# A change to a kernel

A Trainium2 kernel in raw Bass. Each change is traced through the code before it is run; then its result is given, and at the end why.

## The inputs

From the reference program:

~~~python
kernel_name = 'mk_macaron_d1_jaxref_r8_9536fc'
_drawn_inputs = setup_inputs
def setup_inputs(seed: int=0):
    np.random.seed(seed)
    _w = jnp.asarray
    def _L0_attn_setup():
        import jax, jax.numpy as jnp
        import numpy as np
        B, T, D, S = (8, 512, 256, 128)
        def _layernorm(x, gamma, beta, eps=1e-05):
            mu = jnp.mean(x, axis=-1, keepdims=True)
            var = jnp.var(x, axis=-1, keepdims=True)
            return (x - mu) * jax.lax.rsqrt(var + eps) * gamma + beta
        key = jax.random.key(seed)
        ks = jax.random.split(key, 9)
        sd = 0.02
        return {'x': jax.random.normal(ks[0], (B, T, D), dtype=jnp.float32), 'gamma': jnp.ones((D,), dtype=jnp.float32), 'beta': jnp.zeros((D,), dtype=jnp.float32), 'W_in': jax.random.normal(ks[1], (D, 3 * S), dtype=jnp.float32) * sd, 'b_in': jnp.zeros((3 * S,), dtype=jnp.float32), 'W_out': jax.random.normal(ks[2], (S, D), dtype=jnp.float32) * sd, 'b_out': jnp.zeros((D,), dtype=jnp.float32), 'W_skip': jax.random.normal(ks[3], (D, D), dtype=jnp.float32) * sd, 'b_skip': jnp.zeros((D,), dtype=jnp.float32)}
    _L0_attn_in = _L0_attn_setup()
    def _L0_ffn_setup():
        import jax, jax.numpy as jnp
        import numpy as np
        import math
        N_EMBD = 256
        N_HEAD = 16
        HEAD_DIM = N_EMBD // N_HEAD
        B, T = (2, 256)
        key = jax.random.key(seed)
        k1, k2, k3 = jax.random.split(key, 3)
        x = jax.random.normal(k1, (B, T, N_EMBD), dtype=jnp.float32)
        W_gate = jax.random.normal(k2, (N_HEAD, N_EMBD), dtype=jnp.float32) * 0.02
        W_qkv = jax.random.normal(k3, (3 * N_EMBD, N_EMBD), dtype=jnp.float32) * 0.02
        return {'x': x, 'W_gate': W_gate, 'W_qkv': W_qkv}
    _L0_ffn_in = _L0_ffn_setup()
    _d = {'L0_attn_x': _L0_attn_in['x'], 'L0_attn_gamma': _L0_attn_in['gamma'], 'L0_attn_beta': _L0_attn_in['beta'], 'L0_attn_W_in': _L0_attn_in['W_in'], 'L0_attn_b_in': _L0_attn_in['b_in'], 'L0_attn_W_out': _L0_attn_in['W_out'], 'L0_attn_b_out': _L0_attn_in['b_out'], 'L0_attn_W_skip': _L0_attn_in['W_skip'], 'L0_attn_b_skip': _L0_attn_in['b_skip'], 'L0_ffn_W_gate': _L0_ffn_in['W_gate'], 'L0_ffn_W_qkv': _L0_ffn_in['W_qkv']}
    _x0 = _d['L0_attn_x']
    _d['L0_attn_x'] = jax.random.normal(jax.random.fold_in(jax.random.key(seed), 1), (1, 2048, 256), dtype=_x0.dtype)
    del _x0
    return _d
def setup_inputs(seed=0):
    import zlib
    import numpy as np
    out = dict(_drawn_inputs(seed))
    spreads = {'L0_attn_gamma': (1.0, 0.6),
     'L0_attn_beta': (0.0, 0.8),
     'L0_attn_b_in': (0.0, 0.8),
     'L0_attn_b_out': (0.0, 0.1),
     'L0_attn_b_skip': (0.0, 0.1)}
    factors = {'L0_attn_W_in': 3.771,
     'L0_attn_W_out': 3.696,
     'L0_ffn_W_gate': 4.967,
     'L0_ffn_W_qkv': 4.142}
    for name, (base, spread) in spreads.items():
        noise = np.random.default_rng([zlib.crc32(name.encode()), seed]).standard_normal(out[name].shape)
        drawn = base * np.exp(spread * noise) if base else spread * noise
        out[name] = jnp.asarray(drawn.astype(out[name].dtype))
    for name, factor in factors.items():
        out[name] = (out[name] * factor).astype(out[name].dtype)
    return out
~~~

## The kernel

This version passes the check below. Parts that the changes do not touch are left out, as marked.

~~~python
import concourse.bass as bass
from concourse import mybir
from contextlib import ExitStack
T = 2048
D = 256
H = 16
HD = D // H
S = 128
P = 128
EPS = 1e-5
NT = T // P
QW = 512
NCH = T // QW
TC = QW // P
GH = 4
NG = H // GH
NU = NCH * NG
UW = GH * QW
DC = D // P
VW = 32
LAG = 2
RING = 3
TAIL = 3
SCALE = 1.0 / HD ** 0.5
NEG = -1e30
Q_PART = (0, 0, 1, 1, 2, 0)
K_PART = (0, 1, 0, 1, 0, 2)
KQ = HD * len(Q_PART)
KM = KQ + 2
def key_tiles(c):
    return TC * (c + 1)
def slots(c):
    return 2 * key_tiles(c)
def max_banks(c):
    return GH * TC * c + 1 + 2 * GH + GH // 2
def before(of, c):
    return NG * sum(of(i) for i in range(c))
KT_ALL, SLOT_ALL, MB_ALL = (before(f, NCH) for f in (key_tiles, slots, max_banks))
def max_pieces(c):
    banks = []
    for hh in range(GH):
        for i in range(TC):
            for cc in range(c):
                banks.append([(hh, i, cc * QW, QW, 0, cc)])
    k0 = c * QW
    banks.append([(hh, 0, k0, P, P * hh, c) for hh in range(GH)])
    for hh in range(GH):
        banks.append([(hh, 2, k0, 3 * P, 0, c)])
        banks.append([(hh, 3, k0, 4 * P, 0, c)])
        if hh % 2:
            banks.append([(h, 1, k0, 2 * P, 2 * P * (h % 2), c) for h in (hh - 1, hh)])
    assert len(banks) == max_banks(c)
    return banks
def spread(steps, fills, tail):
    out, total, done, put = [], sum(s[2] for s in steps), 0, 0
    n = max(0, fills - tail)
    for s in steps:
        out.append(s)
        done += s[2]
        while put < n and put < n * done / total:
            out.append(("max", put, 0))
            put += 1
    while put < fills:
        out.append(("max", put, 0))
        put += 1
    return out
def unit_steps(c, mc, with_row):
    steps = []
    n = key_tiles(c)
    for j in range(n):
        w = QW - P * (j if j < TC else 0)
        steps.append(("qk", (j, 0), 2 * w))
        steps.append(("qk", (j, 1), 2 * w))
        if j:
            steps.append(("pv", j - 1, 4 * w))
        if j == 1 and with_row:
            steps.append(("row", None, 0))
    steps.append(("pv", n - 1, 4 * P))
    return spread(steps, 0 if mc is None else max_banks(mc), TAIL)
def ring(steps):
    return [a if kind == "max" else kind for kind, a, _ in steps if kind in ("max", "row")]
def key_tile(c, j):
    return (TC * c + j, j) if j < TC else (j - TC, 0)
def ahead(l, c, hf):
    if hf == 0:
        return l, c, LAG
    if c < NCH - 1:
        return l, c + 1, 0
    return (l + 1, 0, 0) if l == 0 else None
def pair_steps(l, c, hf, last):
    nxt = ahead(l, c, hf)
    return unit_steps(c, nxt and nxt[1], not last)
def pairs():
    return [(2 * NCH * l + 2 * c + hf, l, c, hf) for l in range(2) for c in range(NCH) for hf in range(2)]
def side_work():
    side = {b: [] for b in range(4 * NCH)}
    side[0] = [("norm", 0, 0), ("turn", 0, 0), ("norm", 0, 1), ("heads", 0, 0), ("turn", 0, 1),
               ("keys", 0, 0), ("heads", 0, 1), ("norm", 0, 2), ("keys", 0, 1)]
    side[1] += [("turn", 0, 2), ("heads", 0, 2), ("norm", 0, 3)]
    side[2] += [("keys", 0, 2)]
    side[3] += [("turn", 0, 3), ("heads", 0, 3)]
    side[3] += [("norms", 0, 0)]
    side[4] += [("keys", 0, 3)]
    for c in range(NCH):
        at = side[2 * c + 4]
        at += [("turns", 0, c)]
        if c:
            at += [("turn", 1, c - 1)]
        at += [("gates", 0, c)]
        if c < NCH - 1:
            at += [("norms", 0, c + 1)]
        if c:
            at += [("heads", 1, c - 1)]
        at += [("branch", 0, c), ("norm", 1, c)]
        if c:
            side[2 * c + 5] += [("keys", 1, c - 1)]
    last = NCH - 1
    side[2 * last + 6] += [("turn", 1, last), ("heads", 1, last)]
    side[2 * last + 7] += [("keys", 1, last)]
    return side
SIDE = side_work()
ORDER = [s for b in sorted(SIDE) for s in SIDE[b]]
def norm_number(l, c):
    n = 0
    for kind, ll, cc in ORDER:
        if kind == "norm":
            if (ll, cc) == (l, c):
                return n
            n += 1
        elif kind == "norms":
            n += 2
    raise ValueError(l, c)
def branch_number(c):
    n = 0
    for kind, _, cc in ORDER:
        if kind == "norms":
            if cc == c:
                return n
            n += 2
        n += kind == "norm"
    raise ValueError(c)
def macaron_block(nc, x, gamma, beta, w_in, b_in, w_out, b_out, w_skip, b_skip, w_gate, w_qkv, out):
    f32, bf16 = mybir.dt.float32, mybir.dt.bfloat16
    ALU, ACT, AX = mybir.AluOpType, mybir.ActivationFunctionType, mybir.AxisListType.X
    q_scratch = nc.dram_tensor("q_scratch", (2 * NCH, 3, DC, P, QW), bf16, kind="Internal").ap()
    ctx = ExitStack()
    with ctx:
        def sb(name, shape, dt=f32):
            return ctx.enter_context(nc.sbuf_tensor(name, shape, dt))
        def pb(name, shape, dt=f32):
            return ctx.enter_context(nc.psum_tensor(name, shape, dt))
        def sem(name):
            return ctx.enter_context(nc.semaphore(name))
        x_sb = sb("x_sb", [P, NT, D])
# ... lines 155 to 167 left out
        ident = sb("ident", [P, P])
# ... lines 169 to 204 left out
        o_sb = sb("o_sb", [P, QW])
        rec = sb("rec", [P, GH * TC])
        y_att = sb("y_att", [P, GH * TC, HD])
# ... lines 208 to 218 left out
        ps_o = pb("ps_o", [P, QW])
        ps_m = ps_x[2]
        ps_ob = ps_o[:, 0:QW // 2].bitcast(bf16)
        def as_rows(bank):
            return bank[0:2 * GH * TC, 0:P // 2].bitcast(bf16)
# ... lines 224 to 267 left out
        s_oe = sem("s_oe")
        s_ot = sem("s_ot")
        s_rc = sem("s_rc")
        s_ya = sem("s_ya")
        s_xa = sem("s_xa")
# ... lines 273 to 286 left out
        def bands(c):
            return x_sb[:, TC * c:TC * c + TC, :]
        @block.sync
        def _(sp):
            for c in range(NCH):
                sp.dma_start(bands(c), x[0, c * QW:(c + 1) * QW, :].rearrange("(t p) d -> p t d", p=P))\
                    .then_inc(s_xld[c], 16)
            sp.dma_start(w_in_sb[:, :, :], w_in.rearrange("(a p) e -> p a e", p=P)).then_inc(s_wld[1], 16)
            sp.dma_start(w_skip_sb[:, :, :], w_skip.rearrange("(a p) e -> p a e", p=P)).then_inc(s_wld[1], 16)
            sp.dma_start(w_out_sb[:, :], w_out).then_inc(s_wld[1], 16)
            sp.dma_start(gamma_c[:, :], gamma.rearrange("(a p) -> p a", p=P),
                         allow_slow_non_contiguous=True).then_inc(s_wld[2], 16)
            sp.dma_start(beta_c[:, :], beta.rearrange("(a p) -> p a", p=P),
                         allow_slow_non_contiguous=True).then_inc(s_wld[2], 16)
            sp.dma_start(b_in_c[:, :], b_in.rearrange("(a p) -> p a", p=P),
                         allow_slow_non_contiguous=True).then_inc(s_wld[2], 16)
            sp.dma_start(b_out_r[:, :], b_out.partition_broadcast(P)).then_inc(s_wld[3], 16)
            sp.dma_start(b_skip_r[:, :], b_skip.partition_broadcast(P)).then_inc(s_wld[3], 16)
            def heads(l, c):
                n = NCH * l + c
                sp.wait_ge(s_q3, 2 * n + 2)
                sp.dma_start(q_scratch[n].rearrange("a b p t -> p a b t"), q_part[:, :, :, :])\
                    .then_inc(s_qw, 16)
                sp.wait_ge(s_qw, 16 * (n + 1))
                for r, part in enumerate(Q_PART):
                    for b in range(DC):
                        w = UW * NG // DC
                        o = c * UW * NG + b * w
                        sp.dma_start(
                            q_t[HD * r:HD * r + HD, o:o + w].rearrange("p (h t) -> p h t", t=QW),
                            q_scratch[n, part, b].rearrange("(h d) t -> d h t", d=HD),
                        ).then_inc(s_qt[r], 16)
            def rows_of_maxima(l, v):
                sp.wait_ge(s_mr, v + (NU * l + 1))
                sp.dma_start(q_t[KQ:KM, bass.ds(v * UW, UW)], m_row[:, :]).then_inc(s_md, 16)
            for b, l, c, hf in pairs():
                for kind, ll, cc in SIDE[b]:
                    if kind == "heads":
                        heads(ll, cc)
                if b == 0:
                    rows_of_maxima(0, 0)
                v = NG * c + 2 * hf + 1
                rows_of_maxima(l, v)
                if v + 1 < NU:
                    rows_of_maxima(l, v + 1)
                elif l == 0:
                    rows_of_maxima(1, 0)
                if l == 1 and hf == 1:
                    sp.wait_ge(s_xa, 1 + NU + NG * (c + 1))
                    sp.dma_start(out[0, c * QW:(c + 1) * QW, :].rearrange("(t p) d -> p t d", p=P),
                                 bands(c)).then_inc(s_out, 16)
            sp.wait_ge(s_out, 16 * NCH)
        @block.gpsimd
        def _(pool):
            g = nc.gpsimd
            n_own = [0]
            def own(ins):
                n_own[0] += 1
                ins.then_inc(s_pch, 1)
                pool.wait_ge(s_pch, n_own[0])
            pool.sem_inc(s_xa, 1)
            pool.sem_inc(s_md, 16)
# ... lines 349 to 360 left out
            own(g.memset(v_l[:, :, :, :], 0.0))
            g.memset(v_l[:, :, :, HD:HD + 1], 2.0).then_inc(s_const, 1)
            pool.wait_ge(s_wld[2], 48)
            own(g.tensor_scalar(b_half[:, :], b_in_c[:, 0:1], 0.5, None, ALU.mult))
            pool.wait_ge(s_wld[3], 32)
            g.tensor_tensor(b_sum[:, :], b_out_r[:, :], b_skip_r[:, :], op=ALU.add).then_inc(s_bsum, 1)
            pool.wait_ge(s_const, 1)
            pool.wait_ge(s_bsum, 1)
            def rstd_of(k):
                pool.wait_ge(s_var, k + 1)
                own(g.tensor_scalar(var[:, :], mv[:, :, 1], EPS, None, ALU.add))
                g.tensor_tensor(rstd[:, :], var[:, :], half[:, :], op=ALU.pow).then_inc(s_std, 1)
            def heads(l, c):
                n = NCH * l + c
                for b in range(DC):
                    pool.wait_ge(s_q2, 2 * n + b + 1)
                    g.tensor_tensor(q_part[:, 2, b, :], q_rest[:, b, :], q_part[:, 1, b, :],
                                    op=ALU.subtract).then_inc(s_q3, 1)
                pool.wait_ge(s_k1, n + 1)
                g.tensor_tensor(k_rest[:, :, :], kv[:, :, 0:HD], k_rows[:, :, 0:HD], op=ALU.subtract)\
                    .then_inc(s_kr, 1)
                pool.wait_ge(s_kr, n + 1)
                pool.wait_ge(s_k2, n + 1)
                g.tensor_tensor(k_rows[:, :, KQ - HD:KQ], k_rest[:, :, :], k_rows[:, :, HD:2 * HD],
                                op=ALU.subtract).then_inc(s_krow, 1)
            def unit(l, c, hf, it):
                un = NU * l + NG * c + 2 * hf + it
                for j in range(TC):
                    for hp in range(2):
                        pool.wait_ge(s_exp, it * slots(c) + (SLOT_ALL * l + before(slots, c) + 2 * hf * slots(c)
                                                             + 2 * j + hp + 3))
                        g.tensor_tensor(pace[:, 2 * j + hp:2 * j + hp + 1], half[:, 0:1], half[:, 0:1], op=ALU.add)
                        pr = probs[:, j % 2, 2 * hp:2 * hp + 2, P * j:P * j + P]
                        g.affine_select(out=pr, in_=pr, compare_op=ALU.is_ge, fill=0.0, base=0,
                                        pattern=[[0, 2], [1, P]], channel_multiplier=-1).then_inc(s_msk, 1)
                pool.wait_ge(s_ya, un + 2)
                xs = x_sb[:, TC * c:TC * c + TC, bass.ds(it * GH * HD + 2 * hf * GH * HD, GH * HD)]
                g.tensor_tensor(xs, xs, y_att[:, :, :].rearrange("p (i h) d -> p i (h d)", h=GH),
                                op=ALU.add).then_inc(s_xa, 1)
            def norm(l, c):
                rstd_of(norm_number(l, c))
            def norms(l, c):
                k = branch_number(c)
                rstd_of(k)
                rstd_of(k + 1)
            def turns(l, c):
                pool.wait_ge(s_ln, branch_number(c) + 1)
                g.tensor_tensor(bands(c), bands(c), b_sum[:, :].unsqueeze(1).to_broadcast([P, TC, D]),
                                op=ALU.add).then_inc(s_xb, 1)
            def gates(l, c):
                pool.wait_ge(s_al, c + 1)
                if c:
                    pool.wait_ge(s_h, c)
                g.tensor_scalar(keep[:, :], th[:, :], -0.5, 0.5, ALU.mult, ALU.add)
                g.tensor_scalar(alpha[:, :], th[:, :], 0.5, 0.5, ALU.mult, ALU.add).then_inc(s_kp, 1)
                pool.wait_ge(s_h, c + 1)
                pool.wait_ge(s_tc, c + 1)
                if c:
                    pool.wait_ge(s_rp, 2 * c)
                g.tensor_tensor(y_rec[:, :], hst[:, c % 2, :], tc_sb[:, :], op=ALU.mult).then_inc(s_yr, 1)
            work = {"norm": norm, "norms": norms, "turns": turns, "heads": heads, "gates": gates}
            for b, l, c, hf in pairs():
                for kind, ll, cc in SIDE[b]:
                    if kind in work:
                        work[kind](ll, cc)
                with pool.Fori(0, 2) as it:
                    unit(l, c, hf, it)
        @block.scalar
        def _(act):
            a = nc.scalar
            act.sem_inc(s_exp, 2)
            act.sem_inc(s_oe, 1)
            act.dma_start(wqkv_n[:, :, :], w_qkv.rearrange("(r p) d -> p r d", p=P)).then_inc(s_wld[0], 16)
            act.dma_start(wg_n[:, :], w_gate).then_inc(s_wld[0], 16)
            for r in range(6):
                act.wait_ge(s_wt, r + 1)
# ... lines 437 to 441 left out
            def turn(l, c):
                k = norm_number(l, c)
                n = NCH * l + c
                act.wait_ge(s_tp, k + 1)
                if n:
                    act.wait_ge(s_qp, 2 * n)
                a.activation(ut[:, 0, :], ps_s[0][:, 0, :], ACT.Copy).then_inc(s_ta, 1)
            def heads(l, c):
                n = NCH * l + c
                act.wait_ge(s_gd, n + 1)
                a.activation(ge[:, :, :], gd[:, :, :], ACT.Exp).then_inc(s_ge, 1)
# ... lines 453 to 469 left out
            def keys(l, c):
                act.wait_ge(s_ktp, NCH * l + c + 1)
                a.activation(k_tl[:, l, c * QW:(c + 1) * QW], ps_ob, ACT.Copy).then_inc(s_kt, 1)
            def row(l, v, bank):
                act.wait_ge(s_mt, v + (NU * l + 2))
                act.wait_ge(s_md, 16 * v + (16 * NU * l + 16))
                a.activation(m_row[:, :], as_rows(bank), ACT.Copy).then_inc(s_mr, 1)
            def unit(l, c, hf, it, with_row):
                s0 = SLOT_ALL * l + before(slots, c) + 2 * hf * slots(c)
                k0 = KT_ALL * l + before(key_tiles, c) + 2 * hf * key_tiles(c)
                uses = ring(pair_steps(l, c, hf, not with_row))
                for j in range(key_tiles(c)):
                    i = key_tile(c, j)[1]
                    for hp in range(2):
                        act.wait_ge(s_qk, it * slots(c) + (s0 + 2 * j + hp + 1))
                        if hp == 0:
                            act.wait_ge(s_pv, it * key_tiles(c) + (k0 + j + 1))
                        a.activation(probs[:, j % 2, 2 * hp:2 * hp + 2, P * i:QW],
                                     ps_s[hp][:, :, P * i:QW], ACT.Exp, scale=SCALE).then_inc(s_exp, 1)
                    if j == 2 and with_row:
                        row(l, it + (NG * c + 2 * hf + 1), ps_x[uses.index("row") % RING])
                act.wait_ge(s_pv, it * key_tiles(c) + (k0 + key_tiles(c) + 2))
                a.activation(o_sb[:, :], ps_o[:, :], ACT.Copy).then_inc(s_oe, 1)
            def turns(l, c):
                k = branch_number(c)
                act.wait_ge(s_tp, k + 1)
                if c:
                    act.wait_ge(s_rp, 2 * c)
                a.activation(g_xt[:, 0, :], ps_s[0][:, 0, :], ACT.Copy).then_inc(s_ta, 1)
                act.wait_ge(s_tp, k + 2)
                if c == 0:
                    act.wait_ge(s_wld[2], 48)
                else:
                    act.wait_ge(s_gp, 3 * c)
                a.activation(u2t[:, 0, :], ps_s[1][:, 0, :], ACT.Identity, scale=gamma_c[:, 0:1],
                             bias=beta_c[:, 0:1]).then_inc(s_ta, 1)
            def gates(l, c):
                act.wait_ge(s_gp, 3 * c + 1)
                if c:
                    act.wait_ge(s_kp, c)
                else:
                    act.wait_ge(s_bsum, 1)
                a.activation(th[:, :], ps_x[0][:, :], ACT.Tanh, bias=b_half[:, 0:1], scale=0.5)\
                    .then_inc(s_al, 1)
                act.wait_ge(s_gp, 3 * c + 3)
                if c:
                    act.wait_ge(s_yr, c)
                a.activation(tc_sb[:, :], ps_m[:, :], ACT.Tanh, bias=b_in_c[:, 2:3]).then_inc(s_tc, 1)
# ... lines 518 to 531 left out
        def _(dve):
# ... lines 533 to 536 left out
            def own(ins):
                n_own[0] += 1
                ins.then_inc(s_dch, 1)
                dve.wait_ge(s_dch, n_own[0])
# ... lines 541 to 553 left out
            def norm(l, c):
                n = NCH * l + c
                if l == 0:
                    dve.wait_ge(s_xld[c], 16)
                else:
                    dve.wait_ge(s_x2, 2 * c + 2)
                if n:
                    dve.wait_ge(s_tp, norm_number(*divmod(n - 1, NCH)) + 1)
                layer_norm(norm_number(l, c), bands(c), u)
            def turn(l, c):
                n = NCH * l + c
                dve.wait_ge(s_tp, norm_number(l, c) + 1)
                if n:
                    dve.wait_ge(s_qp, 2 * n)
                v_.tensor_copy(ut[:, 1, :], ps_s[0][:, 1, :]).then_inc(s_tb, 1)
            def heads(l, c):
# ... lines 570 to 588 left out
                for t in range(TC):
                    m = TC * n + t
                    dve.wait_ge(s_kvp, m + 1)
                    w = pick[:, t, :, :].rearrange("p a h -> p (a h)")
                    v_.tensor_tensor(prod[:, :].rearrange("p (g d) -> p g d", d=HD),
                                     ps_x[t % 2][:, :].rearrange("p (g d) -> p g d", d=HD),
                                     w.unsqueeze(2).to_broadcast([P, 2 * H, HD]), op=ALU.mult)\
                        .then_inc(s_kvr, 1)
                    dve.wait_ge(s_kvr, m + 1)
                    last = v_.tensor_reduce(kv[:, t, :].rearrange("p (a d) -> p a d", a=2),
                                            prod[:, :].rearrange("p (a h d) -> p a d h", a=2, h=H),
                                            axis=AX, op=ALU.add)
                    if t < TC - 1:
                        own(last)
                    else:
                        last.then_inc(s_kv, 1)
                        dve.wait_ge(s_kv, n + 1)
                    if t % 2 == 0:
                        b = t // 2
                        dve.wait_ge(s_q1, 2 * n + b + 1)
                        if n:
                            dve.wait_ge(s_q3, 2 * n)
                        v_.tensor_tensor(q_rest[:, b, :], ps_s[1][:, b, :], q_part[:, 0, b, :],
                                         op=ALU.subtract).then_inc(s_qr, 1)
            mxp_h = mxp[:, :, :].rearrange("p (h i) c -> p h i c", h=GH)
            def maxima(l, mc, mg0, it, uses):
                b0 = MB_ALL * l + before(max_banks, mc) + mg0 * max_banks(mc)
                for r, n in enumerate(uses):
                    if n == "row":
                        continue
                    dve.wait_ge(s_xmm, it * max_banks(mc) + (b0 + n + 1))
                    hh, i, _, w, _, piece = max_pieces(mc)[n][0]
                    heads = len(max_pieces(mc)[n])
                    v_.tensor_reduce(mxp_h[:, hh:hh + heads, i, piece],
                                     ps_x[r % RING][:, 0:heads * w].rearrange("p (h k) -> p h k", k=w),
                                     axis=AX, op=ALU.max).then_inc(s_xrd, 1)
            def join(l, mc, mg0, it):
                nv = NU * l + NG * mc + mg0
                b0 = MB_ALL * l + before(max_banks, mc) + mg0 * max_banks(mc)
                dve.wait_ge(s_xrd, it * max_banks(mc) + (b0 + max_banks(mc) + 2))
                v_.tensor_reduce(mxf[:, :], mxp[:, :, 0:mc + 1], axis=AX, op=ALU.max).then_inc(s_c1, 1)
                dve.wait_ge(s_c1, it + (nv + 1))
                dve.wait_ge(s_mt, it + (nv + 1))
                v_.tensor_copy(mx2[:, 0:GH * TC], mxf[:, :]).then_inc(s_c2, 1)
                dve.wait_ge(s_c2, it + (nv + 1))
                v_.tensor_tensor(mx2[:, GH * TC:], mxf[:, :], mx2[:, 0:GH * TC], op=ALU.subtract)\
                    .then_inc(s_mx, 1)
                dve.wait_ge(s_mx, it + (nv + 1))
            def unit(l, c, hf, it, last):
                un = NU * l + NG * c + 2 * hf
                nxt = ahead(l, c, hf)
                if nxt:
                    maxima(*nxt, it, ring(pair_steps(l, c, hf, last)))
                    join(*nxt, it)
                dve.wait_ge(s_ot, it + (un + 1))
                o = ps_o[:, :].rearrange("p (g e) -> p g e", e=VW)
                v_.reciprocal(rec[:, :], o[:, :, HD]).then_inc(s_rc, 1)
                dve.wait_ge(s_rc, it + (un + 1))
                dve.wait_ge(s_xa, it + (un + 1))
                v_.tensor_tensor(y_att[:, :, :], o[:, :, 0:HD],
                                 rec[:, :].unsqueeze(2).to_broadcast([P, GH * TC, HD]), op=ALU.mult)\
                    .then_inc(s_ya, 1)
                dve.wait_ge(s_ya, it + (un + 2))
            def norms(l, c):
                k = branch_number(c)
                dve.wait_ge(s_xa, 1 + NG * (c + 1))
                if c:
                    dve.wait_ge(s_tp, branch_number(c - 1) + 2)
                layer_norm(k, bands(c), u1)
                layer_norm(k + 1, u1, u2)
            def turns(l, c):
                k = branch_number(c)
                dve.wait_ge(s_tp, k + 1)
                if c:
                    dve.wait_ge(s_rp, 2 * c)
                v_.tensor_copy(g_xt[:, 1, :], ps_s[0][:, 1, :]).then_inc(s_tb, 1)
                dve.wait_ge(s_tp, k + 2)
                if c == 0:
                    dve.wait_ge(s_wld[2], 48)
                else:
                    dve.wait_ge(s_gp, 3 * c)
                v_.tensor_scalar(u2t[:, 1, :], ps_s[1][:, 1, :], gamma_c[:, 1:2], beta_c[:, 1:2],
                                 ALU.mult, ALU.add).then_inc(s_tb, 1)
            def gates(l, c):
                dve.wait_ge(s_kp, c + 1)
                dve.wait_ge(s_gp, 3 * c + 2)
                v_.scalar_tensor_tensor(inp[:, :], ps_x[1][:, :], b_in_c[:, 1:2], alpha[:, :],
                                        ALU.add, ALU.mult).then_inc(s_in, 1)
                dve.wait_ge(s_in, c + 1)
                h0 = hst[:, (c - 1) % 2, QW - 1:QW] if c else 0.0
                if c:
                    dve.wait_ge(s_yr, c)
                v_.tensor_tensor_scan(hst[:, c % 2, :], keep[:, :], inp[:, :], h0, ALU.mult, ALU.add)\
                    .then_inc(s_h, 1)
                dve.wait_ge(s_h, c + 1)
            def branch(l, c):
                dve.wait_ge(s_xb, c + 1)
                for i in range(2):
                    dve.wait_ge(s_rp, 2 * c + i + 1)
                    xs = x_sb[:, TC * c + 2 * i:TC * c + 2 * i + 2, :].rearrange("p t d -> p (t d)")
                    v_.tensor_tensor(xs, ps_s[0][:, i, :], xs, op=ALU.add).then_inc(s_x2, 1)
            work = {"norm": norm, "turn": turn, "heads": heads, "norms": norms, "turns": turns,
                    "gates": gates, "branch": branch}
            for b, l, c, hf in pairs():
                for kind, ll, cc in SIDE[b]:
                    if kind in work:
                        work[kind](ll, cc)
                if b == 0:
                    for g0 in range(LAG):
                        maxima(0, 0, g0, 0, range(max_banks(0)))
                        join(0, 0, g0, 0)
                if ahead(l, c, hf):
                    with dve.Fori(0, 2) as it:
                        unit(l, c, hf, it, False)
                else:
                    unit(l, c, hf, 0, False)
                    unit(l, c, hf, 1, True)
        @block.tensor
        def _(pe):
            mm, tr = nc.tensor.matmul, nc.tensor.transpose
            pe.sem_inc(s_pv, 2)
            pe.sem_inc(s_mt, 1)
            pe.wait_ge(s_const, 1)
            pe.wait_ge(s_wld[0], 32)
            for r in range(6):
                if r >= 2:
                    pe.wait_ge(s_wte, r - 1)
                for dc in range(DC):
                    last = tr(ps_s[r % 2][:, dc, 0:P], wqkv_n[:, r, dc * P:(dc + 1) * P], ident[:, :])
                last.then_inc(s_wt, 1)
            for dc in range(DC):
                last = tr(ps_x[0][:, dc * H:(dc + 1) * H], wg_n[:, dc * P:(dc + 1) * P], ident[0:H, 0:H])
            last.then_inc(s_wt, 1)
            pe.wait_ge(s_wte, 7)
            def transpose_rows(k, src, dst):
                pe.wait_ge(s_ln, k + 1)
                if k:
                    pe.wait_ge(s_ta, k)
                    pe.wait_ge(s_tb, k)
                for dc in range(DC):
                    for t in range(TC):
                        last = tr(dst[:, dc, t * P:(t + 1) * P], src[:, t, dc * P:(dc + 1) * P], ident[:, :])
                last.then_inc(s_tp, 1)
            def turn(l, c):
                transpose_rows(norm_number(l, c), u, ps_s[0])
# ... lines 734 to 761 left out
            def keys(l, c):
                n = NCH * l + c
                pe.wait_ge(s_krow, n + 1)
                if n:
                    pe.wait_ge(s_kt, n)
                for t in range(TC):
                    last = tr(ps_ob[:, t * P:(t + 1) * P], k_rows[:, t, :], ident_b[:, :])
                last.then_inc(s_ktp, 1)
            def max_bank(l, mc, mg0, it, n, bank):
                k_t = k_tl[:, l, :]
                for hh, i, key, w, col, piece in max_pieces(mc)[n]:
                    diag = piece == mc
                    q0 = it * UW + ((NG * mc + mg0) * UW + hh * QW + i * P)
                    last = mm(bank[:, col:col + w], q_t[0:KQ, bass.ds(q0, P)], k_t[0:KQ, key:key + w],
                              start=True, stop=not diag)
                    if diag:
                        last = mm(bank[:, col + w - P:col + w], ident_b[:, :], mask_qk[:, :],
                                  start=False, stop=True)
                last.then_inc(s_xmm, 1)
            def unit(l, c, hf, it, with_row):
                u_loc = NG * c + 2 * hf
                un = NU * l + u_loc
                s0 = SLOT_ALL * l + before(slots, c) + 2 * hf * slots(c)
                nxt = ahead(l, c, hf)
                if nxt:
                    ml, mc, mg0 = nxt
                    per = max_banks(mc)
                    b0 = MB_ALL * ml + before(max_banks, mc) + mg0 * per
                else:
                    per, b0 = 0, MB_ALL * 2
                steps = pair_steps(l, c, hf, not with_row)
                k_t, v_sb = k_tl[:, l, :], v_l[:, l, :, :]
                uses = ring(steps)
                pe.wait_ge(s_md, it * 16 + 16 * (un + 2))
                r = 0
                for kind, arg, _ in steps:
                    if kind == "qk":
                        j, hp = arg
                        kt, i = key_tile(c, j)
                        pe.wait_ge(s_exp, it * slots(c) + (s0 + 2 * j + hp + 1))
                        for hh in range(2):
                            q0 = it * UW + (u_loc * UW + (2 * hp + hh) * QW + P * i)
                            last = mm(ps_s[hp][:, hh, P * i:QW], k_t[0:KM, kt * P:(kt + 1) * P],
                                      q_t[0:KM, bass.ds(q0, QW - P * i)], start=True, stop=True)
                        last.then_inc(s_qk, 1)
                    elif kind == "pv":
                        j = arg
                        kt, i = key_tile(c, j)
                        if j < TC:
                            pe.wait_ge(s_msk, it * 2 * TC + (2 * TC * un + 2 * j + 2))
                        else:
                            pe.wait_ge(s_exp, it * slots(c) + (s0 + 2 * j + 4))
                        if j == 0:
                            pe.wait_ge(s_ya, it + (un + 1))
                        for hh in range(GH):
                            last = mm(ps_o[VW * hh:VW * hh + VW, P * i:QW], v_sb[:, kt, :],
                                      probs[:, j % 2, hh, P * i:QW], start=j == 0, stop=j == key_tiles(c) - 1)
                        last.then_inc(s_pv, 1)
                    else:
                        if r < RING:
                            pe.wait_ge(s_xrd, it * per + (b0 + 2))
                        elif uses[r - RING] == "row":
                            pe.wait_ge(s_mr, it + (un + 2))
                        else:
                            pe.wait_ge(s_xrd, it * per + (b0 + uses[r - RING] + 3))
                        if kind == "row":
                            pe.wait_ge(s_mx, it + (un + 2))
                            tr(as_rows(ps_x[r % RING]), mx2[:, :], ident_b[:, :]).then_inc(s_mt, 1)
                        else:
                            max_bank(ml, mc, mg0, it, arg, ps_x[r % RING])
                        r += 1
                pe.wait_ge(s_oe, it + (un + 2))
                if with_row:
                    pe.wait_ge(s_mr, it + (un + 2))
                for i in range(TC):
                    last = tr(ps_o[:, i * P:(i + 1) * P], o_sb[:, i * P:(i + 1) * P], ident[:, :])
                last.then_inc(s_ot, 1)
            def turns(l, c):
                k = branch_number(c)
                transpose_rows(k, u1, ps_s[0])
                transpose_rows(k + 1, u2, ps_s[1])
            def gates(l, c):
                k = branch_number(c)
                pe.wait_ge(s_ta, k + 2)
                pe.wait_ge(s_tb, k + 2)
                if c == 0:
                    pe.wait_ge(s_wld[1], 48)
                for b, bank in enumerate((ps_x[0], ps_x[1], ps_m)):
                    for dc in range(DC):
                        last = mm(bank[:, :], w_in_sb[:, dc, b * S:(b + 1) * S], u2t[:, dc, :],
                                  start=dc == 0, stop=dc == DC - 1)
                    last.then_inc(s_gp, 1)
            def gates_read(c):
                pe.wait_ge(s_al, c + 1)
                pe.wait_ge(s_in, c + 1)
                pe.wait_ge(s_tc, c + 1)
            def branch(l, c):
                pe.wait_ge(s_yr, c + 1)
                for t in range(TC):
                    o = ps_s[0][:, t // 2, (t % 2) * D:(t % 2 + 1) * D]
                    mm(o, y_rec[:, t * P:(t + 1) * P], w_out_sb[:, :], start=True, stop=False)
                    mm(o, g_xt[:, 0, t * P:(t + 1) * P], w_skip_sb[:, 0, :], start=False, stop=False)
                    last = mm(o, g_xt[:, 1, t * P:(t + 1) * P], w_skip_sb[:, 1, :], start=False, stop=True)
                    if t % 2:
                        last.then_inc(s_rp, 1)
            def leave(kind, l, c):
                n = NCH * l + c
                if kind in ("turn", "turns"):
                    k = norm_number(l, c) if kind == "turn" else branch_number(c) + 1
                    pe.wait_ge(s_ta, k + 1)
                    pe.wait_ge(s_tb, k + 1)
                elif kind == "heads":
                    pe.wait_ge(s_gd, n + 1)
                    pe.wait_ge(s_kvr, TC * (n + 1))
                    pe.wait_ge(s_qr, 2 * (n + 1))
                elif kind == "keys":
                    pe.wait_ge(s_kt, n + 1)
                elif kind == "gates":
                    gates_read(c)
                elif kind == "branch":
                    pe.wait_ge(s_x2, 2 * c + 2)
            work = {"turn": turn, "heads": heads, "keys": keys, "turns": turns, "gates": gates,
                    "branch": branch}
            for b, l, c, hf in pairs():
                if any(kind in work for kind, _, _ in SIDE[b]) and b:
                    un = NU * l + NG * c + 2 * hf
                    s0 = SLOT_ALL * l + before(slots, c) + 2 * hf * slots(c)
                    pe.wait_ge(s_exp, s0 + 2)
                    if any(kind == "keys" for kind, _, _ in SIDE[b]):
                        pe.wait_ge(s_ya, un + 1)
                    nxt = ahead(l, c, hf)
                    if nxt:
                        ml, mc, mg0 = nxt
                        pe.wait_ge(s_xrd, MB_ALL * ml + before(max_banks, mc) + mg0 * max_banks(mc) + 2)
                done = []
                for kind, ll, cc in SIDE[b]:
                    if kind in work:
                        if kind == "heads":
                            for k2, _, c2 in done:
                                if k2 == "gates":
                                    gates_read(c2)
                        work[kind](ll, cc)
                        done.append((kind, ll, cc))
                for kind, ll, cc in done:
                    leave(kind, ll, cc)
                nxt = ahead(l, c, hf)
                if b == 0:
                    for r in range(len(Q_PART)):
                        pe.wait_ge(s_qt[r], 16 * DC)
                    for g0 in range(LAG):
                        for n in range(max_banks(0)):
                            pe.wait_ge(s_xrd, g0 * max_banks(0) + 2 + max(0, n + 1 - RING))
                            max_bank(0, 0, g0, 0, n, ps_x[n % RING])
                    pe.wait_ge(s_mx, 1)
                    pe.wait_ge(s_xrd, LAG * max_banks(0) + 2)
                    tr(as_rows(ps_x[max_banks(0) % RING]), mx2[:, :], ident_b[:, :]).then_inc(s_mt, 1)
                    pe.wait_ge(s_mr, 1)
                if nxt and nxt[2] == 0:
                    n = NCH * nxt[0] + nxt[1]
                    pe.wait_ge(s_kt, n + 1)
                    for r in range(len(Q_PART)):
                        pe.wait_ge(s_qt[r], 16 * DC * (n + 1))
                if nxt:
                    with pe.Fori(0, 2) as it:
                        unit(l, c, hf, it, True)
                else:
                    unit(l, c, hf, 0, True)
                    unit(l, c, hf, 1, False)
_INS = ['L0_attn_x', 'L0_attn_gamma', 'L0_attn_beta', 'L0_attn_W_in', 'L0_attn_b_in', 'L0_attn_W_out',
        'L0_attn_b_out', 'L0_attn_W_skip', 'L0_attn_b_skip', 'L0_ffn_W_gate', 'L0_ffn_W_qkv']
_OUTS = [((1, T, D), 'float32')]
def kernel(**inputs):
    import numpy as _np
    import concourse.bacc as _bacc
    from concourse import mybir as _mybir
    from concourse.bass_utils import run_bass_kernel_spmd as _run
    nc = _bacc.Bacc("TRN2", target_bir_lowering=False, num_devices=1)
    arrays, args = {}, []
    for name in _INS:
        a = _np.ascontiguousarray(inputs[name])
        arrays[f"in_{name}_dram"] = a
        args.append(nc.dram_tensor(f"in_{name}_dram", a.shape, _mybir.dt.from_np(a.dtype), kind="ExternalInput").ap())
    for i, (shape, dtype) in enumerate(_OUTS):
        dt = _mybir.dt.from_np(_np.dtype(dtype))
        args.append(nc.dram_tensor(f"out_{i}_dram", shape, dt, kind="ExternalOutput").ap())
    macaron_block(nc, *args)
    r = _run(nc, [arrays], core_ids=[0])
    got = tuple(r.results[0][f"out_{i}_dram"] for i in range(len(_OUTS)))
    return got[0]
~~~

## The check

Each version is built for the chip and then run in the instruction-level simulator with its race detector on. The run must end, and the outputs must be finite and agree with the reference within bounds. A version can fail by a data race, a semaphore race, a deadlock, NaN or inf, wrong values, a read of memory that it has not written, or a refusal by the build. The simulator fills memory that was never written with NaN and refuses most reads of bytes that still belong to an earlier tile.

## Change 1, to the kernel above

~~~diff
--- before.py
+++ after.py
@@ -71,6 +71,8 @@
         w = QW - P * (j if j < TC else 0)
         steps.append(("qk", (j, 0), 2 * w))
         steps.append(("qk", (j, 1), 2 * w))
+        if j == 0:
+            steps.append(("finish", None, 0))
         if j:
             steps.append(("pv", j - 1, 4 * w))
         if j == 1 and with_row:
@@ -79,6 +81,14 @@
     return spread(steps, 0 if mc is None else max_banks(mc), TAIL)
 def ring(steps):
     return [a if kind == "max" else kind for kind, a, _ in steps if kind in ("max", "row")]
+def banks_by_finish(steps):
+    early, late, r, passed = [], [], 0, False
+    for kind, a, _ in steps:
+        if kind == "max":
+            (late if passed else early).append((r, a))
+        passed = passed or kind == "finish"
+        r += kind in ("max", "row")
+    return early, late
 def key_tile(c, j):
     return (TC * c + j, j) if j < TC else (j - TC, 0)
 def ahead(l, c, hf):
@@ -103,15 +113,15 @@
     side[4] += [("keys", 0, 3)]
     for c in range(NCH):
         at = side[2 * c + 4]
-        at += [("turns", 0, c)]
         if c:
             at += [("turn", 1, c - 1)]
+        at += [("turns", 0, c)]
         at += [("gates", 0, c)]
-        if c < NCH - 1:
-            at += [("norms", 0, c + 1)]
         if c:
             at += [("heads", 1, c - 1)]
         at += [("branch", 0, c), ("norm", 1, c)]
+        if c < NCH - 1:
+            side[2 * c + 5] += [("norms", 0, c + 1)]
         if c:
             side[2 * c + 5] += [("keys", 1, c - 1)]
     last = NCH - 1
@@ -383,7 +393,13 @@
                 pool.wait_ge(s_k2, n + 1)
                 g.tensor_tensor(k_rows[:, :, KQ - HD:KQ], k_rest[:, :, :], k_rows[:, :, HD:2 * HD],
                                 op=ALU.subtract).then_inc(s_krow, 1)
-            def unit(l, c, hf, it):
+            def add_outputs(l, c, hf, it):
+                pool.wait_ge(s_ya, it + (NU * l + NG * c + 2 * hf + 1))
+                t0, dt, g0, dg = (TC * c, 0, 1, 1) if hf else (TC * ((c - 1) % NCH), TC * (1 if c else 1 - NCH), NG - 1, 1 - NG)
+                xs = x_sb[:, bass.ds(it * dt + t0, TC), bass.ds(it * (dg * GH * HD) + g0 * GH * HD, GH * HD)]
+                g.tensor_tensor(xs, xs, y_att[:, :, :].rearrange("p (i h) d -> p i (h d)", h=GH),
+                                op=ALU.add).then_inc(s_xa, 1)
+            def unit(l, c, hf, it, first):
                 un = NU * l + NG * c + 2 * hf + it
                 for j in range(TC):
                     for hp in range(2):
@@ -393,10 +409,8 @@
                         pr = probs[:, j % 2, 2 * hp:2 * hp + 2, P * j:P * j + P]
                         g.affine_select(out=pr, in_=pr, compare_op=ALU.is_ge, fill=0.0, base=0,
                                         pattern=[[0, 2], [1, P]], channel_multiplier=-1).then_inc(s_msk, 1)
-                pool.wait_ge(s_ya, un + 2)
-                xs = x_sb[:, TC * c:TC * c + TC, bass.ds(it * GH * HD + 2 * hf * GH * HD, GH * HD)]
-                g.tensor_tensor(xs, xs, y_att[:, :, :].rearrange("p (i h) d -> p i (h d)", h=GH),
-                                op=ALU.add).then_inc(s_xa, 1)
+                    if j == 0 and not first:
+                        add_outputs(l, c, hf, it)
             def norm(l, c):
                 rstd_of(norm_number(l, c))
             def norms(l, c):
@@ -423,8 +437,13 @@
                 for kind, ll, cc in SIDE[b]:
                     if kind in work:
                         work[kind](ll, cc)
-                with pool.Fori(0, 2) as it:
-                    unit(l, c, hf, it)
+                if b == 0:
+                    unit(l, c, hf, 0, True)
+                    unit(l, c, hf, 1, False)
+                else:
+                    with pool.Fori(0, 2) as it:
+                        unit(l, c, hf, it, False)
+            add_outputs(2, 0, 0, 0)
         @block.scalar
         def _(act):
             a = nc.scalar
@@ -613,9 +632,7 @@
             mxp_h = mxp[:, :, :].rearrange("p (h i) c -> p h i c", h=GH)
             def maxima(l, mc, mg0, it, uses):
                 b0 = MB_ALL * l + before(max_banks, mc) + mg0 * max_banks(mc)
-                for r, n in enumerate(uses):
-                    if n == "row":
-                        continue
+                for r, n in uses:
                     dve.wait_ge(s_xmm, it * max_banks(mc) + (b0 + n + 1))
                     hh, i, _, w, _, piece = max_pieces(mc)[n][0]
                     heads = len(max_pieces(mc)[n])
@@ -634,21 +651,27 @@
                 v_.tensor_tensor(mx2[:, GH * TC:], mxf[:, :], mx2[:, 0:GH * TC], op=ALU.subtract)\
                     .then_inc(s_mx, 1)
                 dve.wait_ge(s_mx, it + (nv + 1))
-            def unit(l, c, hf, it, last):
-                un = NU * l + NG * c + 2 * hf
-                nxt = ahead(l, c, hf)
-                if nxt:
-                    maxima(*nxt, it, ring(pair_steps(l, c, hf, last)))
-                    join(*nxt, it)
-                dve.wait_ge(s_ot, it + (un + 1))
+            def finish(un, it):
+                dve.wait_ge(s_ot, it + un)
                 o = ps_o[:, :].rearrange("p (g e) -> p g e", e=VW)
                 v_.reciprocal(rec[:, :], o[:, :, HD]).then_inc(s_rc, 1)
-                dve.wait_ge(s_rc, it + (un + 1))
-                dve.wait_ge(s_xa, it + (un + 1))
+                dve.wait_ge(s_rc, it + un)
+                dve.wait_ge(s_xa, it + un)
                 v_.tensor_tensor(y_att[:, :, :], o[:, :, 0:HD],
                                  rec[:, :].unsqueeze(2).to_broadcast([P, GH * TC, HD]), op=ALU.mult)\
                     .then_inc(s_ya, 1)
-                dve.wait_ge(s_ya, it + (un + 2))
+                dve.wait_ge(s_ya, it + (un + 1))
+            def unit(l, c, hf, it, first, last):
+                un = NU * l + NG * c + 2 * hf
+                nxt = ahead(l, c, hf)
+                early, late = banks_by_finish(pair_steps(l, c, hf, last))
+                if nxt:
+                    maxima(*nxt, it, early)
+                if not first:
+                    finish(un, it)
+                if nxt:
+                    maxima(*nxt, it, late)
+                    join(*nxt, it)
             def norms(l, c):
                 k = branch_number(c)
                 dve.wait_ge(s_xa, 1 + NG * (c + 1))
@@ -695,14 +718,15 @@
                         work[kind](ll, cc)
                 if b == 0:
                     for g0 in range(LAG):
-                        maxima(0, 0, g0, 0, range(max_banks(0)))
+                        maxima(0, 0, g0, 0, list(enumerate(range(max_banks(0)))))
                         join(0, 0, g0, 0)
-                if ahead(l, c, hf):
+                if b == 0 or not ahead(l, c, hf):
+                    unit(l, c, hf, 0, b == 0, False)
+                    unit(l, c, hf, 1, False, b > 0)
+                else:
                     with dve.Fori(0, 2) as it:
-                        unit(l, c, hf, it, False)
-                else:
-                    unit(l, c, hf, 0, False)
-                    unit(l, c, hf, 1, True)
+                        unit(l, c, hf, it, False, False)
+            finish(2 * NU, 0)
         @block.tensor
         def _(pe):
             mm, tr = nc.tensor.matmul, nc.tensor.transpose
@@ -778,7 +802,12 @@
                         last = mm(bank[:, col + w - P:col + w], ident_b[:, :], mask_qk[:, :],
                                   start=False, stop=True)
                 last.then_inc(s_xmm, 1)
-            def unit(l, c, hf, it, with_row):
+            def finish(un, it):
+                pe.wait_ge(s_oe, it + (un + 1))
+                for i in range(TC):
+                    last = tr(ps_o[:, i * P:(i + 1) * P], o_sb[:, i * P:(i + 1) * P], ident[:, :])
+                last.then_inc(s_ot, 1)
+            def unit(l, c, hf, it, first, with_row):
                 u_loc = NG * c + 2 * hf
                 un = NU * l + u_loc
                 s0 = SLOT_ALL * l + before(slots, c) + 2 * hf * slots(c)
@@ -817,6 +846,9 @@
                             last = mm(ps_o[VW * hh:VW * hh + VW, P * i:QW], v_sb[:, kt, :],
                                       probs[:, j % 2, hh, P * i:QW], start=j == 0, stop=j == key_tiles(c) - 1)
                         last.then_inc(s_pv, 1)
+                    elif kind == "finish":
+                        if not first:
+                            finish(un, it)
                     else:
                         if r < RING:
                             pe.wait_ge(s_xrd, it * per + (b0 + 2))
@@ -830,12 +862,8 @@
                         else:
                             max_bank(ml, mc, mg0, it, arg, ps_x[r % RING])
                         r += 1
-                pe.wait_ge(s_oe, it + (un + 2))
                 if with_row:
                     pe.wait_ge(s_mr, it + (un + 2))
-                for i in range(TC):
-                    last = tr(ps_o[:, i * P:(i + 1) * P], o_sb[:, i * P:(i + 1) * P], ident[:, :])
-                last.then_inc(s_ot, 1)
             def turns(l, c):
                 k = branch_number(c)
                 transpose_rows(k, u1, ps_s[0])
@@ -888,7 +916,7 @@
                     s0 = SLOT_ALL * l + before(slots, c) + 2 * hf * slots(c)
                     pe.wait_ge(s_exp, s0 + 2)
                     if any(kind == "keys" for kind, _, _ in SIDE[b]):
-                        pe.wait_ge(s_ya, un + 1)
+                        pe.wait_ge(s_oe, un + 1)
                     nxt = ahead(l, c, hf)
                     if nxt:
                         ml, mc, mg0 = nxt
@@ -921,12 +949,13 @@
                     pe.wait_ge(s_kt, n + 1)
                     for r in range(len(Q_PART)):
                         pe.wait_ge(s_qt[r], 16 * DC * (n + 1))
-                if nxt:
+                if b == 0 or not nxt:
+                    unit(l, c, hf, 0, b == 0, True)
+                    unit(l, c, hf, 1, False, b == 0)
+                else:
                     with pe.Fori(0, 2) as it:
-                        unit(l, c, hf, it, True)
-                else:
-                    unit(l, c, hf, 0, True)
-                    unit(l, c, hf, 1, False)
+                        unit(l, c, hf, it, False, True)
+            finish(2 * NU, 0)
 _INS = ['L0_attn_x', 'L0_attn_gamma', 'L0_attn_beta', 'L0_attn_W_in', 'L0_attn_b_in', 'L0_attn_W_out',
         'L0_attn_b_out', 'L0_attn_W_skip', 'L0_attn_b_skip', 'L0_ffn_W_gate', 'L0_ffn_W_qkv']
 _OUTS = [((1, T, D), 'float32')]
~~~

### Trace

1. Hunks in order.
 - `unit_steps`: a weight-0 `finish` step after the two j=0 qk steps.
 - `banks_by_finish`: splits the (ring index, bank) pairs around it.
 - `side_work`: `turn` goes before `turns`; `norms(0,c+1)` moves from side[2c+4] to side[2c+5].
 - Pool: the add of `y_att` into `x_sb` becomes `add_outputs`, run one unit late, with a tail call; s_ya, s_xa.
 - DVE: `maxima` takes pairs; `finish` (ps_o, rec, y_att; s_ot, s_rc, s_xa, s_ya) sits between early and late maxima.
 - PE: the `o_sb` to `ps_o` transposes become `finish`; the wait before `keys` changes from s_ya to s_oe.
 - Loops: pair 0 is unrolled, with tail finishes.

2. `spread` with the new step: weight 0 leaves `done` and `total` alone, so no bank moves. Banks due after qk(0,1) come before `finish`. `ring` and the row index used by ACT ignore `finish`. PE raises `r` only on max and row, as `banks_by_finish` does; the row comes at j=1, hence in the late part. The prelude passes `list(enumerate(...))`, the same pairs as before.

3. Counts of the delayed finish. s_oe starts at 1, so after unit un-1 it is un+1; PE `finish` waits `it + (un + 1)`. s_ot after finishing unit un-1 is un; DVE waits `it + un`. s_rc is the same. The old code waited s_xa un+1 for unit un, so un is right for un-1. s_ya becomes un+1, which `pv` j=0 and `add_outputs` await. Unit 1: s_oe 2, s_ot 1, s_xa 1, s_ya 2. Unit 16: 17, 16, 16, 17. Tail with 32: s_oe 33, s_ot 32, s_xa 32, s_ya 33; all are reachable. The initial s_ya increment is in a left-out part; the old waits need it equal to 1.

4. Can ps_o be overwritten too early? ACT copies it to `o_sb` after the last pv, and PE transposes into it after s_oe. DVE reads it after s_ot. The next writer is pv(0), held by `pe.wait_ge(s_ya, it + (un + 1))`. The ACT write of the next `o_sb` follows that unit's last s_pv, behind the transposes in PE's program order, and matmuls complete in order per the Trainium skill's page on TensorE. Ordered.

5. `keys` uses `ps_ob`, half of the ps_o bank, now while unit un-1 is not yet finished. The needed values are already in `o_sb`: s_oe >= un+1. Unit un-2's DVE read was ordered before pv(0) of un-1. `leave` waits `s_kt`, so ACT's read is complete before PE's `finish` writes the bank. Clobbering ps_o here loses nothing.

6. The wait removed from the unit's end, s_oe un+2: does side work now meet live PSUM? ps_s is guarded by `pe.wait_ge(s_exp, s0 + 2)`, all earlier exps. ps_x is guarded by the s_xrd wait plus the retained s_mr wait. ps_o is step 5.

7. Cycle within a unit? PE order: qk(0,0), early banks, qk(0,1), early banks, finish, qk(1,x), late banks, pv(0), row. DVE: early, finish, late, join. Early ring waits need only early reads. DVE finish needs s_ot, and s_xa = un from Pool's add in unit un-1. Pool masks j=0 and then waits s_ya; PE reaches its finish without any mask of this unit. join waits s_mt un+3, given by this unit's row, which needs s_mx un+2 from the preceding unit's join. The chain closes without a loop.

8. The `with_row`/`last` arguments. b=0: PE `True`, then `b == 0` = True; DVE last False, then `b > 0` = False. b=15: PE True, then False; DVE False, then True. They match. In the last pair no banks exist and both lists are empty.

9. Indices of `add_outputs`. hf=1: it=0 is unit 4c+1, group 1; it=1 is group 2. hf=0, c=2: it=0 gives tiles from 4, group 3 (unit 7); it=1 gives tiles from 8, group 0. c=0: start 12, then 12-12=0; groups 3, 0. Unit 16 thus adds chunk 3 group 3 of layer 0. Tail call: tiles 12..15, group 3, s_ya 33. All in bounds. On the `Fori` register, `it * 0` (hf=1) and negative factors (hf=0) are new expression forms; the results are nonnegative, and no printed line shows the builder refusing them.

10. norms timing. norms(0,0) in side[3] needs s_xa 5: unit 3 is added in unit 4, pair 2. norms(0,1), side[5], needs 9: unit 7 is added in unit 8, pair 4. norms(0,3), side[9], needs 17: unit 16, pair 8. In the old slots side[4] would have blocked; the move clears it. turns(0,c) in side[2c+4] follows in each case.

11. Numbering. DVE order: norm(0,0..3)=0..3, norms(0,0)=4,5, norm(1,0)=6, norms(0,1)=7,8, norm(1,1)=9, norms(0,2)=10,11, norm(1,2)=12, norms(0,3)=13,14, norm(1,3)=15. PE transposes: side[4] 4,5; side[6] turn 6 then turns 7,8; side[8] 9,10,11; side[10] 12,13,14; side[12] 15. Increasing, so s_tp, s_ta and s_tb count correctly. Transposing 7 into ps_s[0] waits s_ta and s_tb >= 7, after the readers of 6.

12. Heads follow gates, where PE waited s_ta and s_tb >= branch_number+2, covering both ps_s tensors. The heads code is partly left out and so is layer_norm; the printed order of heads before branch is kept. u1 and u2 are rewritten in side[2c+5] after `dve.wait_ge(s_tp, branch_number(c - 1) + 2)`.

13. The SP output wait might close a cycle. Pair 9 waits s_xa 21, given in unit 20, pair 10. Rows for unit 20 are sent by `rows_of_maxima(l, v + 1)` with v=3, before that wait. Side[10]'s heads(1,2) on SP comes after the wait, but PE in pair 10 awaits no s_qt (nxt[2]=2). Chunk 2's queries are awaited in pair 11, after SP has run its pair 10. Pair 11 waits 25, given in unit 24; heads(1,3) is issued in pair 12 and awaited in pair 13. Pair 15 waits 33, the tail add. No cycle.

14. Data order on x_sb: DVE norms waits s_xa, Pool `turns` waits s_ln, DVE branch waits s_xb, and the late adds of layer 0 touch a chunk only before its norms. y_att is rewritten only after s_xa >= un, so the preceding add has read it.

15. Forecast: a pass. The riskiest new access is the use of ps_o by `keys` and then by the delayed transposes; `pe.wait_ge(s_oe, un + 1)` together with `leave`'s s_kt wait closes it. What remains open is the builder's handling of the zero and negative register factors in `add_outputs`, and the left-out lines.

Verdict before the run: it passes the check (chance of passing: 82 in 100).

### Result

The version passed the check.

## Why change 1 passed

A near version deadlocked:

~~~text
DeadlockException: Deadlock detected!
simulate(): machine quiescent with 5 timeline(s) still parked — deadlock:
  Core 0: ACT waits for PE, PE waits for ACT.
  The program has branches, so an instruction said to be still to come may never run.
  Core 0: ACT is stuck at I-2319 (EventSemaphore, just before kernel.py:517): s_tp (Sem116) is 6 and must be >= 8. PE I-10675 (Matmult, kernel.py:754) would add 1, but comes 8 instructions after I-10667, where PE is stuck; 9 more instructions would add to it.
[cut]
~~~

From that version to this one:

~~~diff
--- before.py
+++ after.py
@@ -114,7 +114,7 @@
     for c in range(NCH):
         at = side[2 * c + 4]
-        at += [("turns", 0, c)]
         if c:
             at += [("turn", 1, c - 1)]
+        at += [("turns", 0, c)]
         at += [("gates", 0, c)]
         if c:
~~~

Moving `norms(0, c + 1)` to `side[2 * c + 5]` changes the numbering taken from `ORDER`: `norm(1,0)` becomes 6 and `norms(0,1)` becomes 7 and 8. Before the change they were 8 and 6, 7, so `turns(0,1)` rightly came before `turn(1,0)`. `transpose_rows(k, ...)` waits `pe.wait_ge(s_ta, k)` and the same for `s_tb`, so PE, ACT and DVE must take the transposes in increasing k. With `at += [("turn", 1, c - 1)]` ahead of `at += [("turns", 0, c)]`, `side[6]` runs 6, 7, 8. `side[8]` runs 9, 10, 11 and `side[10]` runs 12, 13, 14.

The near version differs only in that order. Its `side[6]` begins with `turns(0,1)`, k = 7. PE then needs `s_ta` and `s_tb` at 7, but only transposes 0 to 5 have been done. ACT in `turns` waits `act.wait_ge(s_tp, k + 1)`, which is 8. The message prints exactly that: `s_tp` is 6 and must be >= 8, with PE and ACT waiting for each other. PE's I-10667 is likely one of the waits in `transpose_rows`: the increment, I-10675, comes 8 instructions later, matching the 8 transposes. The rule, that the numbering must match the execution order, comes from the code.

The trace in hindsight. The forecast was right. Step 11 decided it: it lists the new numbers, follows the transposes pair by pair as 4,5, then 6,7,8, up to 15, and gives the wait of 7 on `s_ta` and `s_tb`. The closing step called the `keys` use of `ps_o` the riskiest access; the near version's run shows the transpose order was at least as exposed, though step 11 had closed it. The result settles the doubts about the zero and negative factors in `add_outputs`, which the builder accepted, and about the initial `s_ya` increment assumed in step 3. Step 12 rested partly on left-out lines of heads and layer_norm; the simulator run bears those out, and nothing was run on a chip.

To carry over. When a change moves work in a schedule from which semaphore targets are numbered, renumber the items and check that every engine that waits on those counts executes them in increasing number.
